# Deferring the copy of finished segment sums out of the shared PSUM bank in the edge-aggregation pipeline

A Trainium2 kernel in Tile, reviewed for correctness before it was run.

## The reference

~~~python
import numpy as np
import jax
import jax.numpy as jnp
def _softmax(x, axis=-1):
    return jax.nn.softmax(x, axis=axis)
def _gelu(x):
    return jax.nn.gelu(x, approximate=True)
def _silu(x):
    return jax.nn.silu(x)
def _sigmoid(x):
    return jax.nn.sigmoid(x)
def _layernorm(x, axis=-1, eps=1e-05):
    m = jnp.mean(x, axis=axis, keepdims=True)
    v = jnp.var(x, axis=axis, keepdims=True)
    return (x - m) / jnp.sqrt(v + eps)
def _scatter_add(tgt, idx, src, axis=0):
    return tgt.at[idx].add(src)
def _segment_sum(src, seg, n):
    return jax.ops.segment_sum(src, seg, n)
kernel_name = 'mk_gnn_resnorm_d1_gnn_r8_b42399'
def setup_inputs(seed: int=0):
    np.random.seed(seed)
    _w = jnp.asarray
    def _rec_inputs():
        import jax
        import jax.numpy as jnp
        _gk = jax.random.key(seed)
        x = -0.000202 + 1 * jax.random.normal(jax.random.fold_in(_gk, 1), (12500, 128), jnp.float32)
        _s = jax.random.randint(jax.random.fold_in(_gk, 2), (200000,), 0, 12500, jnp.int32)
        _d = jax.random.randint(jax.random.fold_in(_gk, 3), (200000,), 0, 12500, jnp.int32)
        _loop = jnp.arange(12500, dtype=jnp.int32)
        src = jnp.concatenate([_s, _d, _loop])
        dst = jnp.concatenate([_d, _s, _loop])
        _o = jnp.argsort(dst, stable=True)
        src = src[_o]
        dst = dst[_o]
        return (x, src, dst)
    x, src, dst = _rec_inputs()
    def _L0_gnn_setup():
        import jax, jax.numpy as jnp
        import numpy as np
        N_NODES = 6250
        N_EDGES = 100000
        IN_FEAT = 128
        OUT_FEAT = 128
        key = jax.random.key(seed)
        ks = jax.random.split(key, 9)
        s = 1.0 / np.sqrt(IN_FEAT)
        return {'x': jax.random.normal(ks[0], (N_NODES, IN_FEAT), dtype=jnp.float32), 'src': jax.random.randint(ks[1], (N_EDGES,), 0, N_NODES), 'dst': jax.random.randint(ks[2], (N_EDGES,), 0, N_NODES), 'W1': jax.random.uniform(ks[3], (IN_FEAT, OUT_FEAT), jnp.float32, -s, s), 'b1': jax.random.uniform(ks[4], (OUT_FEAT,), jnp.float32, -s, s), 'W2': jax.random.uniform(ks[5], (OUT_FEAT, 1), jnp.float32, -s, s), 'b2': jax.random.uniform(ks[6], (1,), jnp.float32, -s, s), 'W4': jax.random.uniform(ks[7], (IN_FEAT, OUT_FEAT), jnp.float32, -s, s), 'b4': jax.random.uniform(ks[8], (OUT_FEAT,), jnp.float32, -s, s)}
    _L0_gnn_all = _L0_gnn_setup()
    _L0_gnn_in = {k: v for k, v in _L0_gnn_all.items() if k in ('W1', 'b1', 'W2', 'b2', 'W4', 'b4')}
    del _L0_gnn_all
    return {'x': x, 'src': src, 'dst': dst, 'L0_gnn_W1': _L0_gnn_in['W1'], 'L0_gnn_b1': _L0_gnn_in['b1'], 'L0_gnn_W2': _L0_gnn_in['W2'], 'L0_gnn_b2': _L0_gnn_in['b2'], 'L0_gnn_W4': _L0_gnn_in['W4'], 'L0_gnn_b4': _L0_gnn_in['b4']}
def reference(x, src, dst, L0_gnn_W1, L0_gnn_b1, L0_gnn_W2, L0_gnn_b2, L0_gnn_W4, L0_gnn_b4):
    import jax
    import jax.numpy as jnp
    def _L0_gnn_ref(x, src, dst, W1, b1, W2, b2, W4, b4):
        import jax, jax.numpy as jnp
        import numpy as np
        N_NODES = 6250
        N_EDGES = 100000
        IN_FEAT = 128
        OUT_FEAT = 128
        n_nodes = x.shape[0]
        theta = x[dst] - x[src]
        w = jax.nn.sigmoid(jax.nn.relu(theta @ W1 + b1) @ W2 + b2)
        w_theta = w * theta
        agg = jax.ops.segment_sum(w_theta, dst, num_segments=n_nodes)
        indeg = jax.ops.segment_sum(jnp.ones((dst.shape[0], 1), x.dtype), dst, num_segments=n_nodes)
        return agg + indeg * (x @ W4 + b4)
    x = _layernorm(x + _L0_gnn_ref(x, src, dst, L0_gnn_W1, L0_gnn_b1, L0_gnn_W2, L0_gnn_b2, L0_gnn_W4, L0_gnn_b4), axis=-1)
    return x
_drawn_inputs = setup_inputs
def setup_inputs(seed=0):
    import zlib
    import numpy as np
    out = dict(_drawn_inputs(seed))
    spreads = {}
    factors = {'L0_gnn_b1': 26.638}
    for name, (base, spread) in spreads.items():
        noise = np.random.default_rng([zlib.crc32(name.encode()), seed]).standard_normal(out[name].shape)
        drawn = base * np.exp(spread * noise) if base else spread * noise
        out[name] = jnp.asarray(drawn.astype(out[name].dtype))
    for name, factor in factors.items():
        out[name] = (out[name] * factor).astype(out[name].dtype)
    return out
~~~

## The kernel before

This version passed the check below.

Parts that the change does not touch are left out, as marked.

~~~python
from contextlib import ExitStack, contextmanager
import concourse.bass as bass
import concourse.tile as tile
from concourse import mybir
from concourse.bass import IndirectOffsetOnAxis, ds
from concourse.masks import make_identity
from concourse._compat import with_exitstack
F32 = mybir.dt.float32
BF16 = mybir.dt.bfloat16
F16 = mybir.dt.float16
I32 = mybir.dt.int32
U16 = mybir.dt.uint16
AF = mybir.ActivationFunctionType
OP = mybir.AluOpType
AX = mybir.AxisListType
SP = mybir.EngineType.SP
IN_ORDER = {mybir.EngineType.PE, mybir.EngineType.DVE, mybir.EngineType.Activation}
P = 128
D = 128
K = 8
J = K // 2
KV = 4
BE = K * P
SUB = 2
SW = 56
HALF = 64
AW = 130
ZW = 2 * AW
G = 4
TC = 8
TG = 7
NZ = 6
NW = 4
AHEAD = 4
LEAD = 3
LB = 5
NH = 8
NX = NH // 2
FIRST = P // K
MORE = 10
PLAIN = FIRST + MORE
HS = 16
HR = 40
HT = 2
HB = 8
HX = HB + SUB
RG = 4
HK = HR * HS
HQ = HK // P
HOT = P * HT
LEADS = (0, 1, 2, 2, 3, 4, 5, 6, 6, 7)
NU = 4
BP = J * P
RW = BP + HK
NO = 3
NY = 3
W0 = 4
LISTS = 2
S2 = P // LISTS
CE = 1656
HL = CE // LISTS
WL = HL + 1
BL = BE // LISTS
BPL = BL // 2
HE = HS // LISTS
HKL = HR * HE
BIG = 1 << 14
AREA = 1 << 14
TOP = (1 << 23) + 63 * AREA
MOVES = 9
LOW = 9
UNIT = 2.0 ** -23
REL = HOT << LOW
NOT = P
EPS = 1e-5
# ... lines 76 to 89 left out
):
    nc = tc.nc
    N = x.shape[0]
    E = src.shape[0]
    E1 = PLAIN * BE
    NS = PLAIN - (E1 - E) // CE
    NF = PLAIN + (E - E1) // CE
    TAIL = E - E1 - (NF - PLAIN) * CE
    NK = NS // SUB
    JT = -(-TAIL // (2 * P))
# ... lines 100 to 104 left out
    n0 = len(chunks) * P * TC
    while n0 < N:
        t = max(1, (N - n0) // P)
        p_ = min(P, (N - n0) // t)
        chunks.append((n0, p_, t))
        n0 += p_ * t
    const = ctx.enter_context(tc.tile_pool(name="const", bufs=1))
    dram = ctx.enter_context(tc.tile_pool(name="dram", bufs=1, space=bass.MemoryType.DRAM))
    z = dram.tile([N, 2 * D], F32, name="z")
    u_d = dram.tile([N, D], F32, name="u_d")
    ep = ctx.enter_context(tc.tile_pool(name="edges", bufs=1))
    pp = ctx.enter_context(tc.tile_pool(name="placed", bufs=2))
    sets = [(s0, min(S2, NS - s0), min(S2, NF - s0)) for s0 in range(PLAIN, NS, S2)]
    placed = {0: (const.tile([P, K, PLAIN], I32, name="src0"),
                  const.tile([P, K, PLAIN], BF16, name="rel0"), None)}
# ... lines 120 to 127 left out
    def load(i):
        s0, n, full = sets[i]
        es = ep.tile([P, WL], I32, name="es")
        ed = ep.tile([P, WL], I32, name="ed")
        dp = ep.tile([P, 1], I32, name="dp")
# ... lines 133 to 150 left out
    of_buf = const.tile([P, HT * RG * HB * HS], F32, name="of")
    tabs = const.tile([P, HR, HT, D], F32, name="tabs")
# ... lines 153 to 171 left out
    wts = const.tile([P, 2, D], F32, name="wts")
# ... lines 173 to 177 left out
    wni = const.tile([P, 2, D], F32, name="wni")
# ... lines 179 to 182 left out
    for name, v in (("w2_r", W2), ("b4_r", b4)):
        rows[name] = const.tile([P, D], F32, name=name)
# ... lines 185 to 187 left out
    w2_c = const.tile([P, 1], F32, name="w2_c")
    nc.sync.dma_start(w2_c, W2)
    b2_c = const.tile([P, 1], F32, name="b2_c")
# ... lines 191 to 194 left out
    ident_b = const.tile([P, P], BF16, name="ident_b")
    iota_row = const.tile([P, P], F32, name="iota_row")
    nc.gpsimd.iota(iota_row, pattern=[[1, P]], base=0, channel_multiplier=0,
                   allow_small_or_imprecise_dtypes=True)
    iota_p = const.tile([P, 1], F32, name="iota_p")
    nc.gpsimd.iota(iota_p, pattern=[[0, 1]], base=0, channel_multiplier=1,
                   allow_small_or_imprecise_dtypes=True)
    lag = const.tile([P, HALF], F32, name="lag")
# ... lines 203 to 217 left out
    places = const.tile([P, 1 << LOW], I32, name="places")
    nc.gpsimd.iota(places, pattern=[[1, 1 << LOW]], base=0, channel_multiplier=0)
    nc.vector.tensor_scalar(places, places, 1 << 29, None, op0=OP.bitwise_or)
    eps_c = const.tile([P, 1], F32, name="eps_c")
    nc.vector.memset(eps_c, EPS)
    ones_r = const.tile([1, P], F32, name="ones_r")
    nc.vector.memset(ones_r, 1.0)
    cps = ctx.enter_context(tc.tile_pool(name="ps_c", bufs=1, space=bass.MemoryType.PSUM))
    fix = cps.tile([P, 512], F32, name="fix")
# ... lines 227 to 230 left out
    own_f = const.tile([P, D], F32, name="own_f")
    gate = fix[:, 2 * P - 2 * K:2 * P].rearrange("p (i k) -> p i k", k=K)
    w2_f = w2_r.rearrange("p (o m) -> p o m", o=1)
    oh_all = const.tile([P, NO * RW], F32, name="oh")
    assert NO * BE <= NO * RW
    at_first = const.tile([P, PLAIN // SUB], F32, name="at_first")
    y2_buf = [const.tile([P, D], F32, name=f"y2{i}") for i in range(2 * NY)]
# ... lines 238 to 241 left out
    away = const.tile([P, 1], F32, name="away")
    mine = const.tile([P, 1], F32, name="mine")
    def constants():
        nc.vector.tensor_copy(ident_b, ident)
        nc.vector.tensor_scalar_mul(wneg, wts[:, 0, :], -1.0)
        nc.scalar.activation(fix[:, :HALF], iota_row[:, :HALF], AF.Copy)
        nc.scalar.activation(w2_b, w2_r, AF.Copy)
        half = const.tile([P, 1], F32, name="half")
        nc.vector.tensor_scalar(half, iota_p, float(HALF), -float(HALF), op0=OP.is_ge, op1=OP.mult)
# ... lines 251 to 256 left out
        nodes = const.tile([P, HT], F32, name="nodes")
        node_c = const.tile([P, 1], F32, name="node_c")
        nc.vector.tensor_scalar(node_c, iota_p, float(HT), None, op0=OP.mult)
        nc.vector.tensor_scalar(nodes, iota_row[:, :HT], node_c, -1.0, op0=OP.add, op1=OP.mult)
        most = const.tile([P, 1], F32, name="most")
        nc.vector.memset(most, float(SW + HKL))
        return nodes, most
    xw_buf = [const.tile([P, D], F32, name=f"xw{i}") for i in range(5)]
    u_buf = [const.tile([P, D], F32, name=f"u{i}") for i in range(3)]
    for t in xw_buf + u_buf:
        nc.vector.memset(t, 0.0)
    wxh_buf = [const.tile([P, HQ, AW], F32, name=f"wxh{i}") for i in range(3)]
# ... lines 269 to 271 left out
    xT_all = const.tile([P, HX, HK], F32, name="xT")
# ... lines 273 to 279 left out
    hot_src = const.tile([P, NU, RG * HB * HS], F16, name="hot_src")
    hots = {}
    zbuf = [const.tile([P, K, ZW], F32, name=f"zbuf{i}") for i in range(NZ)]
# ... lines 283 to 297 left out
    stage = [t[:, :, :2 * D] for t in zbuf[NX:]]
    stage.append(xT_flat[:, HX * HK - 2 * BE:].rearrange("p (k d) -> p k d", k=K))
    assert late_at + NS <= HX * HK - 2 * BE
    for i in range(NX, NZ):
# ... lines 302 to 304 left out
    def gather(s, eighth=None, behind=None):
# ... lines 306 to 309 left out
        for k in ks:
            if gathers:
                rest = nc.gpsimd.engine_nop()
                tc.add_manual_dep(
                    rest.ins, gathers[-1].ins.name,
                    mybir.DependencyInfo(mybir.DependencyClass.NoSync, mybir.DependencyReason.DATA),
                    reason="between two gathers")
                gathers.append(rest)
            ins = nc.gpsimd.indirect_dma_start(
                out=rows_of(s)[:, k, :], out_offset=None, in_=z if s >= NH else x,
# ... lines 320 to 322 left out
            if s < NH and 0 <= at < len(table_steps):
                waits.append((table_steps[at], mybir.DependencyClass.Sync))
            if behind is not None:
                waits.append((behind, mybir.DependencyClass.Sync))
            for other, kind in waits:
                tc.add_manual_dep(
                    ins.ins, other.ins.name,
                    mybir.DependencyInfo(kind, mybir.DependencyReason.DATA), reason="gathers' pace")
            gathers.append(ins)
    base_f = early(NS)[0:1, :]
    first_c = xT_flat[:, late_at:late_at + NS]
    first_b = const.tile([1, NS], I32, name="first_b")
    step_c = const.tile([P, NK], F32, name="step_c")
    nc.vector.memset(step_c[:, 0:1], 0.0)
    NB = 12
    bad = const.tile([P, 8 + NB * len(sets)], F32, name="bad")
    nc.vector.memset(bad, 0.0)
    def bases(c0, c1, ps):
# ... lines 341 to 344 left out
        pb = ps.tile([P, P * G], F32, name="pxa")[:, :c1 - c0]
# ... lines 346 to 373 left out
    def first_turned(t, ps):
        n = t.shape[0]
        f = turn_f[:n]
        nc.scalar.activation(f, t, AF.Copy)
        pt = ps.tile([P, P * G], F32, name="pxa")[:, :n]
        nc.tensor.transpose(pt, f, ident[:n, :n])
        return pt.rearrange("p (s k) -> p k s", k=K)
    def place_first_src(s0, m, ps, t):
        return nc.scalar.activation(placed[0][0][:, :, s0:s0 + m], first_turned(t, ps), AF.Copy)
    def place_first_dst(s0, m, ps, t):
        pt = first_turned(t, ps)
# ... lines 385 to 388 left out
        nc.vector.tensor_tensor(o, pt, spread_k(first_c), op=OP.subtract)
        nc.scalar.activation(placed[0][1][:, :, s0:s0 + m], o, AF.Copy)
        check(o, SW)
    def place(i, scratch, es, ed, dp):
# ... lines 393 to 397 left out
        c = ep.tile([P, 24], F32, name="col")
# ... lines 399 to 408 left out
        t = ep.tile([P, WL], F32, name="et")
        nc.scalar.activation(t[:, :HL], ed[:, :HL], AF.Identity, scale=float(BIG), bias=c[:, 0:1])
        left = ep.tile([P, WL], F32, name="ew")
# ... lines 412 to 416 left out
        C = -(-HL // 2)
        for j in range(2):
            at = slice(j * C, min(j * C + C, HL))
            m = at.stop - at.start
            step = ep.tile([P, C], F32, name="st")[:, :m]
            v.tensor_sub(step, ed[:, at.start + 1:at.stop + 1], ed[:, at])
            q = ep.tile([P, P * G], F32, name="eq")[:, :m]
# ... lines 424 to 434 left out
        key = ep.tile([P, WL], F32, name="ed")
# ... lines 436 to 447 left out
        was = ep.tile([P, WL], F32, name="es")
        v.tensor_scalar(was.bitcast(I32), turn, (HR - 1) << 23, None, op0=OP.bitwise_xor)
        yield "k"
        tops = ep.tile([P, WL], F32, name="ed")[:, :HKL].rearrange("p (r e) -> p r e", e=HE)
# ... lines 452 to 462 left out
        free = ep.tile([P, WL], F32, name="ew")
# ... lines 464 to 467 left out
        hd = ep.tile([P, P * G], F32, name="eq").bitcast(BF16)
# ... lines 469 to 480 left out
        hrel = pp.tile([P, S2, HQ], BF16, name="hrel")
        for q0 in range(0, HQ, G):
# ... lines 483 to 488 left out
            for at in (slice(h * S2, (h + 1) * S2) for h in range(LISTS)):
                nc.scalar.activation(hrel[at, :, q0:q0 + n_q].rearrange("p j q -> p q j"), pt[at, :, at],
                                     AF.Copy)
        hot_s = dram.tile([HR // RG, S2, LISTS, RG * HE], F16, name=f"hot_s{i}")
        rows_d = dram.tile([S2, RW], BF16, name=f"off_d{i}")
# ... lines 494 to 501 left out
        w = ep.tile([P, WL], I32, name="ed")
        NC = 4
        C = -(-WL // NC)
        assert 3 * C <= WL - HKL // 2 and 2 * HKL <= WL - HKL // 2
        for j in range(NC):
            at = slice(j * C, min(j * C + C, WL))
            m = at.stop - at.start
            pw = ep.tile([P, 2 * C + 1], F32, name="sc")
# ... lines 510 to 544 left out
        for r in range(MOVES):
            m = 1 << r
            u = ep.tile([P, WL], I32, name="ew" if r % 2 else "et")
            bit = ep.tile([P, WL], I32, name="ed" if r else "ew")
# ... lines 549 to 553 left out
        to = ep.tile([P, WL], I32, name="ed")[:, :BL]
# ... lines 555 to 557 left out
        off = ep.tile([P, P * G], F32, name="eq").bitcast(BF16)[:, :BPL]
# ... lines 559 to 562 left out
        t = ep.tile([P, WL], F32, name="ew")
        nc.scalar.activation(t[:, :BPL], to[:, :, 0], AF.Identity, bias=c[:, 1:2])
        v.tensor_scalar(t[:, BPL:BL], to[:, :, 1], float(NOT), None, op0=OP.is_ge)
        src_i = pp.tile([P, K, S2], I32, name="src_i")
        rel = pp.tile([P, K, S2], BF16, name="rel")
        low = ep.tile([P, WL], I32, name="es")[:, :BL]
        v.tensor_scalar(low, w[:, :BL], BIG - 1, None, op0=OP.bitwise_and)
        f = low.bitcast(F32)
        nc.scalar.activation(f, low, AF.Copy)
        ends = f.rearrange("p (e h) -> p h e", h=2)
        for e, to in ((ends, src_i), (t[:, :BL].rearrange("p (h e) -> p h e", h=2), rel)):
# ... lines 574 to 579 left out
            for h in range(2):
                nc.scalar.activation(
                    to[:, h], pt[:, h].rearrange("p k (l s) -> p l k s", l=LISTS), AF.Copy)
        placed[s0] = src_i, rel, rows_d
    with tc.manual_schedule(engines={SP}), tc.tile_pool(name="work", bufs=2) as wp, tc.tile_pool(
        name="ps_y", bufs=2, space=bass.MemoryType.PSUM
    ) as ps_y, tc.tile_pool(
        name="ps_l", bufs=1, space=bass.MemoryType.PSUM
    ) as ps_l:
        parts, blocks = {}, {}
        batch = []
        ready = []
        xTs = []
        def next_xT():
            xTs.append(xT_buf[len(xTs) % len(xT_buf)])
            return xTs[-1]
        turn_y = [0]
        def y_tile():
# ... lines 598 to 600 left out
            return ps_y.tile([P, G, D], F32, name="y")
        def bank(name="pxa"):
            return ps_l.tile([P, P * G], F32, name=name)
# ... lines 604 to 609 left out
        def table_chunk(c, xt):
# ... lines 611 to 613 left out
            for g0 in range(0, m, G):
# ... lines 615 to 617 left out
                for j in range(g):
                    pe = nc.tensor.transpose(px[:, j, :np_], xt[:np_, g0 + j, :], ident[:np_, :np_])
                table_steps.append(pe)
                xT = next_xT()
                nc.scalar.activation(xT[:, :g, :np_], px[:, :g, :np_], AF.Copy)
                py = y_tile()[:np_, :g]
                pu = ps_l.tile([P, G, D], F32, name="pd")[:np_, :g]
# ... lines 625 to 631 left out
                for j in range(g):
                    pe = nc.tensor.matmul(pu[:, j, :], xT[:, j, :np_], wts[:, 1, :],
                                          start=False, stop=j == g - 1)
                table_steps.append(pe)
                nc.scalar.activation(zt[:np_, at, :D], py, AF.Copy)
                nc.scalar.activation(us[:np_, at, :], pu, AF.Copy)
            act = nc.scalar.activation(zt[:np_, :m, D:], xt[:np_, :m, :], AF.Copy)
            for to, t in ((z, zt), (u_d, us)):
                nc.sync.dma_start(
# ... lines 641 to 648 left out
        def load_block(b):
            xw = xw_buf[b % len(xw_buf)]
            blocks[b] = {"first": [], "xw": xw}
            y2 = blocks[b]["y2"] = y2_buf[b % NY]
            y2b = blocks[b]["y2b"] = y2_buf[NY + b % NY] if b * SUB >= PLAIN else y2
            x2 = blocks[b]["x2"] = y2 if b >= W0 else x2_buf[b]
            for h in range(SUB):
                first = nc.values_load(
                    first_b[0:1, b * SUB + h:b * SUB + h + 1], engines=[SP], min_val=0, max_val=N - SW,
                    skip_runtime_bounds_check_because="first_b is at most N - SW")
                blocks[b]["first"].append(first)
                nc.sync.dma_start(xw[h * HALF:h * HALF + SW, :], x[ds(first, SW), :])
                rows = z[ds(first, SW), :D] if b >= W0 else x[ds(first, SW), :]
                to = y2b if h and b * SUB >= PLAIN else x2
                nc.sync.dma_start(to[h * HALF:h * HALF + SW, :], rows)
            if b * SUB >= PLAIN:
                (_, _, rows_d), i = set_of(b * SUB)
                to_all = wp.tile([P, RW], BF16, name="to_all")
                for h in range(SUB):
                    nc.sync.dma_start(
                        to_all[h * HALF:(h + 1) * HALF, :],
                        rows_d[i + h:i + h + 1, :].to_broadcast([HALF, RW]))
                blocks[b]["to_all"] = to_all
        def load_u(b):
            u = blocks[b]["u"] = u_buf[b % len(u_buf)]
            for h, first in enumerate(blocks[b]["first"]):
                nc.sync.dma_start(u[h * HALF:h * HALF + SW, :], u_d[ds(first, SW), :])
        xwT = early(P)
        def window(b):
            d = blocks[b]
            pw = bank()
            nc.tensor.transpose(pw[:, :P], d["x2"], ident)
            nc.scalar.activation(xwT, pw[:, :P], AF.Copy)
            pw = bank()
            nc.tensor.matmul(pw[:, :D], xwT, wts[:, 0, :], start=True, stop=True)
            for h in range(SUB):
                at = slice(h * HALF, h * HALF + SW)
                nc.scalar.activation(d["y2"][at], pw[at, :D], AF.Copy)
        def plain_oh(b):
            return oh_all[:, b % NO * BE:(b % NO + 1) * BE]
# ... lines 689 to 695 left out
        def place_one_hots():
            turned = const.tile([P, 1], F32, name="turned")
# ... lines 698 to 702 left out
        def one_hot(s, halves=(0, 1)):
# ... lines 704 to 716 left out
            if 0 in halves:
                newest_act[0] = nc.scalar.activation(
                    oh, blocks[b]["to_all"], AF.Abs, scale=mine, bias=away)
            if 1 in halves:
                newest_act[0] = nc.scalar.activation(oh, oh, AF.Relu, scale=-1.0, bias=1.0)
                for i in range(SUB):
                    parts[s + i] = {"oh": oh[i * HALF:(i + 1) * HALF]}
        def y_of(s):
            b, h = divmod(s, SUB)
            return blocks[b]["y2b" if h else "y2"][h * HALF:(h + 1) * HALF, :]
        def spread_y(s):
            d = parts[s]
            d["y"] = []
            for k0 in range(0, K, J):
                y = y_tile() if s < PLAIN - 1 else ps_y.tile([P, G, D], F32, name="y")
                d["y"].append(y)
                if s < NH:
                    px = bank().rearrange("p (k e) -> p k e", e=P)
                    for j in range(J):
                        nc.tensor.transpose(px[:, j, :], rows_of(s)[:, k0 + j, :], ident)
                    xT = next_xT()
                    nc.scalar.activation(xT, px[:, :J, :], AF.Copy)
                    for j in range(J):
                        nc.tensor.matmul(y[:, j, :], xT[:, j, :], wneg, start=j == 0, stop=False,
# ... lines 741 to 745 left out
        def one_hot_w(s):
            (_, rel, _), i = set_of(s)
            parts[s]["ow"] = []
            for k0 in range(0, K if s < PLAIN else J, J):
                ow = wp.tile([P, J, HALF], F32, name="ow", bufs=6)
                nc.vector.tensor_tensor(
                    ow, iota_f.to_broadcast([P, J, HALF]),
                    rel[:, k0:k0 + J, i:i + 1].to_broadcast([P, J, HALF]), op=OP.is_equal)
                parts[s]["ow"].append(ow)
        asks = [0]
        def ask(s, behind):
# ... lines 757 to 760 left out
        def logits(s):
            zs = rows_of(s)
            lg = parts[s]["lg"] = wp.tile([P, K, 1], F32, name="lg")
# ... lines 764 to 786 left out
        def gate_sums(s):
# ... lines 788 to 791 left out
            if s >= PLAIN:
                (_, rel, _), i = set_of(s)
                nc.scalar.activation(wx[:, J:, D + 1:], rel[:, J:, i:i + 1], AF.Copy)
        def scale_rows(s, tiles):
            wx = own_of(s)
            for i, k in enumerate(tiles):
                last = nc.scalar.activation(wx[:, k, :D], wx[:, k, :D], AF.Copy, scale=wx[:, k, D:D + 1])
                if i % 2:
                    ask(s, last)
# ... lines 801 to 815 left out
        for g, lead in enumerate(LEADS):
            for at in range(PLAIN - lead, NS, HB):
                fetches.append((max(at, PLAIN), g, min(at + HB, NS)))
        fetches.sort()
        fetches = [(*f, i) for i, f in enumerate(fetches)]
        EP = RG * HS
        def hot_load(f):
            i0, g, i1, i = f
            a = i0
            while a < i1:
                (hot_s, _, n), j = hot_set(a)
                m = min(i1 - a, n - j)
# ... lines 828 to 839 left out
        def hot_products(f):
# ... lines 841 to 844 left out
            pd = ps_l.tile([P, G, P], F32, name="pd").rearrange("p g e -> p (g e)")[:, :w]
# ... lines 846 to 851 left out
        def hot_out(f, pd):
# ... lines 853 to 856 left out
            a = i0
            while a < i1:
                j = (a - PLAIN) % HX
                m = min(i1 - a, HX - j)
                nc.scalar.activation(to[:, j:j + m, q, :, x:x + RG * HE], pd[:, a - i0:a - i0 + m], AF.Copy)
                a += m
        def tables():
# ... lines 864 to 872 left out
        def products_ahead(s, t):
            if t < NS:
                y = ps_y.tile([P, G, D], F32, name="y")
# ... lines 876 to 919 left out
        def hot_weights(s):
            wx = parts[s]["wxh"]
            for q in range(HQ):
                last = nc.scalar.activation(wx[:, q, :D], hot_x(s, q), AF.Copy, scale=wx[:, q, D:D + 1])
            ask(s, last)
            (_, hrel, _), j = hot_set(s)
            owh = parts[s]["owh"] = wp.tile([P, HQ, HALF], F32, name="owh", bufs=3)
# ... lines 927 to 929 left out
        def shift(b):
            sh = blocks[b]["sh"] = wp.tile([P, HALF], F32, name="sh")
# ... lines 932 to 936 left out
        bank_a = ps_l.tile([P, P * G], F32, name="pa")
        def sums_of(s):
            b, h = divmod(s, SUB)
            return bank_a[h * HALF:(h + 1) * HALF, b % 2 * AW:b % 2 * AW + AW]
        def rows_in(s):
            h = s % SUB
            return slice(h * HALF, (h + 1) * HALF)
# ... lines 944 to 948 left out
        def last_terms_of(s):
            d = parts.pop(s)
            terms = []
            if s < PLAIN:
                terms += [(d["ow"][1][:, k, :], own_of(s)[:, J + k, :]) for k in range(J)]
            else:
                terms += [(d["owh"][:, q, :], d["wxh"][:, q, :]) for q in range(HQ)]
            if s:
                at = rows_in(s - 1)
                terms.append((blocks[s // SUB]["sh"][at], blocks[(s - 1) // SUB]["a"][at]))
            return terms
        def add_up(s, t):
            both = []
            if s is not None:
                terms = terms_of(s)
                both.append([(sums_of(s), *x, i == 0, False) for i, x in enumerate(terms)])
            if t is not None:
                terms = last_terms_of(t)
                both.append([(sums_of(t), *x, False, i == len(terms) - 1) for i, x in enumerate(terms)])
            for i in range(max(len(x) for x in both)):
                for x in both:
                    if i < len(x):
                        to, one, w, first, last = x[i]
                        newest[0] = nc.tensor.matmul(to, one, w, start=first, stop=last)
            if t is not None:
                b, h = divmod(t, SUB)
                if h == 0:
                    blocks[b]["a"] = wp.tile([P, AW], F32, name="a", bufs=3)
                nc.scalar.activation(blocks[b]["a"][rows_in(t)], sums_of(t), AF.Copy)
        def own(b):
            d = blocks[b]
            a = d["a"]
            plain = b * SUB < PLAIN
            sw = wp.tile([P, 2], F32, name="sw")
            nc.scalar.activation(sw, a[:, D:], AF.Copy, bias=1.0)
            newest_act[0] = nc.scalar.activation(own_f, d["xw"], AF.Copy, scale=sw[:, 0:1])
            d["deg"] = a[:, D + 1:] if plain else sw[:, 1:]
        rooted = []
        minus = const.tile([P, LB], F32, name="minus")
        nc.vector.memset(minus, -0.5)
        def root():
            for sd, mv, of in rooted:
                m = len(of)
                ready.extend((first, vb, mv[:, j, 0:1], sd[:, j:j + 1])
                             for j, (first, vb) in enumerate(of))
            rooted.clear()
        def normalize(b):
            root()
            d = blocks[b]
            mine = own_f
            nc.vector.tensor_sub(mine, mine, d["a"][:, :D])
            if not batch:
                batch.append((wp.tile([P, LB, 2], F32, name="mv"), []))
            mv, of = batch[0]
            i = len(of)
            v = wp.tile([P, D], F32, name="v", bufs=LB + 1)
            nc.vector.scalar_tensor_tensor(
                v, d["u"], d["deg"], mine, op0=OP.mult, op1=OP.add)
            st = wp.tile([P, nc.vector.BN_STATS_DIM], F32, name="st")
            nc.vector.bn_stats(st, v)
            nc.vector.bn_aggr(mv[:, i, :], st)
            of.append((d["first"], v))
            left = NK - 1 - b
            if len(of) == LB or left < 3:
                m = len(of)
                sd = wp.tile([P, LB], F32, name="sd")
                for p in (
# ... lines 1016 to 1018 left out
                    tc.add_manual_dep(
                        p.ins, gathers[-1].ins.name,
                        mybir.DependencyInfo(mybir.DependencyClass.NoSync, mybir.DependencyReason.DATA),
                        reason="between two gathers")
                    gathers.append(p)
                rooted.append((sd, mv, of))
                batch.clear()
            if left < 3:
                root()
            for _ in range(min(1 if left >= 12 else 3, len(ready))):
                first, vb, mean, rstd = ready.pop(0)
                o = wp.tile([P, D], F32, name="o", bufs=2)
                nc.vector.tensor_scalar(o, vb, mean, rstd, op0=OP.subtract, op1=OP.mult)
# ... lines 1032 to 1038 left out
        def chunk():
            c = len(done)
            xts.extend(table_load(i) for i in range(len(xts), min(c + 3, len(chunks))))
            done.append(table_chunk(c, xts[c]))
        first = place_first_src(0, FIRST, ps_l, src_f)
        gathered = [0]
        def gather_first():
            while gathered[0] < AHEAD and (gathered[0] + 1) * len(chunks) <= (len(done) + 1) * NH:
                gather(gathered[0])
                gathered[0] += 1
# ... lines 1049 to 1063 left out
        def advance(kinds, n=1):
            for _ in range(n):
# ... lines 1066 to 1068 left out
                if steps[1] is None:
                    steps[0] = None
        while len(done) < len(chunks):
            chunk()
            gather_first()
# ... lines 1074 to 1094 left out
        def spend(kinds, most=NS):
            while most and credit[0] > 0 and steps[0] is not None and steps[1] in kinds:
                credit[0] -= cost[steps[1]]
                advance(kinds)
                most -= 1
        def early_part(s):
            b, h = divmod(s, SUB)
            if s == NH:
                tables()
            credit[0] = min(credit[0] + 8.0, 8.0) if s < PLAIN - 5 else 400.0
            spend("kc" if s < NH else "kcbsnmp")
            if s == PLAIN - 4:
                credit[0] = 400.0
                spend("kcbsnmzp")
                assert steps[0] is None
                credit[0] = 0.0
            now = 2 * (s - (PLAIN - 9))
            due = fetches[now:now + 2] if 0 <= now < len(LEADS) else []
            for f in due + [f for f in rest_of if max(f[0] - 5, PLAIN - 3) == s]:
                hot_load(f)
            if h == 0:
                fetch(b + 2)
                if b + 1 < W0:
                    window(b + 1)
                if b:
                    load_u(b - 1)
            if h == 1:
                load_dst((s + 3) // SUB)
            asks[0] = 0
            if s + AHEAD < NH:
                gather(s + AHEAD)
            if s:
                add_up(s - 1, s - 2 if s > 1 else None)
            one_hot_w(s)
            logits(s)
            if s + 1 < PLAIN:
                spread_y(s + 1)
            else:
                products_ahead(NS, PLAIN)
                products_ahead(PLAIN, PLAIN + 1)
            gate_sums(s)
            weigh(s)
            if s + 2 < PLAIN and h == 0:
                one_hot(s + 2)
            if h == 0:
                shift(b)
            if h and b:
                own(b - 1)
            if h == 0 and b > 1:
                normalize(b - 2)
            for f in due:
                hot_tiles(f)
                hot_out(f, hot_products(f))
            if tiled:
                f = tiled.pop()
                opened.append((f, hot_products(f)))
            if opened:
                hot_out(*opened.pop())
            now = due_at(s, 3)
            for f in now[:-1]:
                hot_tiles(f)
                hot_out(f, hot_products(f))
            for f in now[-1:]:
                hot_tiles(f)
                if s == PLAIN - 1:
                    opened.append((f, hot_products(f)))
                else:
                    tiled.append(f)
            if s + 2 >= PLAIN:
                one_hot(PLAIN + 2 * h)
        for s in range(PLAIN):
            early_part(s)
        load_u(PLAIN // SUB - 1)
        normalize(PLAIN // SUB - 2)
        add_up(PLAIN - 1, PLAIN - 2)
        add_up(None, PLAIN - 1)
        own(PLAIN // SUB - 1)
        normalize(PLAIN // SUB - 1)
        def part(s):
            b, h = divmod(s, SUB)
            asks[0] = 0
            credit[0] = min(credit[0] + (3.3 if s < PLAIN + S2 else 2.85), 6.0)
            if s in turns:
                edges[s + 3] = turns[s], load(turns[s])
            if s in edges:
                i, loaded = edges.pop(s)
                assert steps[0] is None
                steps[:] = place(i, lambda: bank("last"), *loaded), "k"
            for f in rest_of:
                if f[0] - 5 == s:
                    hot_load(f)
            if h == 0:
                fetch(b + 2)
                if b - 1 in blocks and "u" not in blocks[b - 1]:
                    load_u(b - 1)
            ended = h == 1 and PLAIN // SUB <= b - 1 < NK
            closed = h == 0 and PLAIN // SUB <= b - 2 < NK
            if opened:
                hot_out(*opened.pop())
            now = due_at(s, 3)
            if now:
                hot_tiles(now[0])
            if s < NS:
                logits(s)
            if PLAIN <= s - 1 < NS:
                add_up(s - 1, s - 2 if s - 2 >= PLAIN else None)
            if s == NS:
                add_up(None, NS - 1)
            if s < NS:
                hot_logits(s)
            if now:
                opened.append((now[0], hot_products(now[0])))
            if s < NS:
                open_gate(s)
                gate_sums(s)
            if s < NS:
                weigh_rest(s, 0)
                hot_gate(s)
                weigh(s)
                hot_weights(s)
                one_hot_w(s)
                if now[1:]:
                    hot_out(*opened.pop())
                    hot_tiles(now[1])
                weigh_rest(s, 1)
                advance("p")
                products_ahead(s + 1, s + 2)
                if now[1:]:
                    opened.append((now[1], hot_products(now[1])))
            if ended and s < NS:
                own(b - 1)
            if h == 0 and s + 4 < NS:
                one_hot(s + 4, (0,))
            if h == 0 and s < NS:
                shift(b)
            if h == 1 and s + 3 < NS:
                one_hot(s + 3, (1,))
            if closed:
                normalize(b - 2)
            if s == NS:
                own(NK - 1)
                normalize(NK - 1)
            ask(s, newest_act[0])
            spend("kcbsnmz")
        with tc.manual_schedule(engines=IN_ORDER):
            for s in range(PLAIN, NS + 1):
                part(s)
    bad_i = const.tile([P, 1], I32, name="bad_i")
    with tc.tile_pool(name="post_ps", bufs=1, space=bass.MemoryType.PSUM) as pps:
        one = const.tile([P, 1], F32, name="one")
        nc.vector.tensor_reduce(one, bad, AX.X, OP.max)
        pb = pps.tile([P, P], F32, name="pb2")
        nc.tensor.transpose(pb, one.to_broadcast([P, P]), ident)
        nc.vector.tensor_reduce(one, pb, AX.X, OP.max)
        nc.vector.tensor_scalar(bad_i, one, 0.0, None, op0=OP.is_gt)
# ... lines 1250 to 1252 left out
def any_dst(tc, x, out, src, dst, wneg, wts, b1, W2, b2_c, b4, b4_r, ident, iota_row, iota_p, eps_c):
    nc = tc.nc
    N = x.shape[0]
    E = src.shape[0]
    NT = -(-N // P)
    NF = N // P
    NR = (NT + 1) * P
    groups = [(t, min(TG, NF - t), P) for t in range(0, NF, TG)]
    if N % P:
        groups.append((NF, 1, N % P))
    with tc.tile_pool(name="g_dram", bufs=1, space=bass.MemoryType.DRAM) as dram:
        z = dram.tile([NR, 2 * D], F32, name="z")
        acc = dram.tile([NR, AW], F32, name="acc")
        with tc.tile_pool(name="g_pre", bufs=1) as ep:
            ZW = 3 * AW
            zero = ep.tile([P, ZW], F32, name="zero")
# ... lines 1269 to 1276 left out
        with tc.tile_pool(name="g_tab", bufs=2) as tp, tc.tile_pool(
            name="g_tab_ps", bufs=2, space=bass.MemoryType.PSUM
        ) as tps:
            for t0, nt, n in groups:
                xs = tp.tile([P, TG, D], F32, name="gx")
# ... lines 1282 to 1286 left out
                ny = tp.tile([P, TG, D], F32, name="gny")
                for j in range(nt):
                    px = tps.tile([P, P], F32, name="gpx")
                    nc.tensor.transpose(px[:, :n], xs[:n, j, :], ident[:n, :n])
                    xT = tp.tile([P, P], F32, name="gxT")
                    nc.scalar.activation(xT[:, :n], px[:, :n], AF.Copy)
                    py = tps.tile([P, D], F32, name="gpy")
                    nc.tensor.matmul(py[:n], xT[:, :n], wneg, start=True, stop=True)
                    nc.scalar.activation(ny[:n, j, :], py[:n], AF.Copy)
                nc.sync.dma_start(rows[:, :, :D], ny[:n, :nt, :])
        with tc.tile_pool(name="gen1", bufs=1) as g1, tc.tile_pool(
            name="gen", bufs=2
        ) as gp, tc.tile_pool(name="gen_ps", bufs=2, space=bass.MemoryType.PSUM) as gps:
            lower = g1.tile([P, P], F32, name="lower")
            nc.vector.tensor_scalar(lower, iota_row, iota_p, None, op0=OP.is_lt)
            spare = g1.tile([P, 1], F32, name="spare")
            nc.vector.tensor_scalar(spare, iota_p, float(N), None, op0=OP.add)
            b1_r = g1.tile([P, D], F32, name="b1_r")
            w2_r = g1.tile([P, D], F32, name="w2_r")
# ... lines 1306 to 1308 left out
            def block(e0, n_k, n_p):
                n_e = n_k * n_p
                si = gp.tile([P, K], I32, name="gsi")
                di = gp.tile([P, K], I32, name="gdi")
# ... lines 1313 to 1316 left out
                df = gp.tile([P, K], F32, name="gdf")
                nc.vector.tensor_copy(df[:n_p, :n_k], di[:n_p, :n_k])
                for k, n in enumerate([n_p] * n_k):
                    zs = gp.tile([P, 2 * D], F32, name="gzs")
                    zd = gp.tile([P, 2 * D], F32, name="gzd")
# ... lines 1322 to 1325 left out
                    h = gp.tile([P, D], F32, name="gh")
                    nc.vector.tensor_sub(h[:n], zs[:n, :D], zd[:n, :D])
                    nc.vector.tensor_add(h[:n], h[:n], b1_r[:n])
                    hs = gp.tile([P, D], F32, name="ghs")
                    lg = gp.tile([P, 1], F32, name="glg")
                    nc.vector.scalar_tensor_tensor(
                        hs[:n], h[:n], 0.0, w2_r[:n], op0=OP.max, op1=OP.mult, accum_out=lg[:n])
                    m = gp.tile([P, AW], F32, name="gm")
# ... lines 1334 to 1337 left out
                    pd = gps.tile([P, P], F32, name="gpd")
                    nc.tensor.transpose(pd[:, :n], df[:n, k:k + 1].to_broadcast([n, P]),
                                        ident[:n, :n])
                    same = gp.tile([P, P], F32, name="gsame")
                    nc.vector.tensor_scalar(same[:n, :n], pd[:n, :n], df[:n, k:k + 1], None,
                                            op0=OP.is_equal)
                    pm = gps.tile([P, AW], F32, name="gpm")
                    nc.tensor.matmul(pm[:n], same[:n, :n], m[:n], start=True, stop=True)
                    a = gp.tile([P, AW], F32, name="ga")
                    nc.scalar.activation(a[:n], pm[:n], AF.Copy)
                    e = gp.tile([P, P], F32, name="ge")
                    c = gp.tile([P, 4], F32, name="gc")
# ... lines 1350 to 1355 left out
                    to = gp.tile([P, 1], I32, name="gto")
# ... lines 1357 to 1367 left out
        with tc.tile_pool(name="g_fin", bufs=2) as fp, tc.tile_pool(
            name="g_fin_ps", bufs=2, space=bass.MemoryType.PSUM
        ) as fps:
            for t0, nt, n in groups:
                for j in range(nt):
                    r0 = (t0 + j) * P
                    a = fp.tile([P, AW], F32, name="fa")
                    nc.sync.dma_start(a[:n], acc[r0:r0 + n, :])
                    xs = fp.tile([P, D], F32, name="fx")
                    nc.sync.dma_start(xs[:n], x[r0:r0 + n, :])
                    px = fps.tile([P, P], F32, name="fpx")
                    nc.tensor.transpose(px[:, :n], xs[:n], ident[:n, :n])
                    xT = fp.tile([P, P], F32, name="fxT")
                    nc.scalar.activation(xT[:, :n], px[:, :n], AF.Copy)
                    py = fps.tile([P, D], F32, name="fpy")
                    nc.tensor.matmul(py[:n], xT[:, :n], wts[:, 1, :], start=True, stop=True)
                    u = fp.tile([P, D], F32, name="fu")
                    nc.vector.tensor_add(u[:n], py[:n], b4_r[:n])
                    sw = fp.tile([P, 1], F32, name="fsw")
                    nc.vector.tensor_scalar(sw[:n], a[:n, D:D + 1], 1.0, None, op0=OP.add)
                    v = fp.tile([P, D], F32, name="fv")
# ... lines 1389 to 1392 left out
                    st = fp.tile([P, nc.vector.BN_STATS_DIM], F32, name="fst")
                    nc.vector.bn_stats(st[:n], v[:n])
                    mv = fp.tile([P, 2], F32, name="fmv")
                    nc.vector.bn_aggr(mv[:n], st[:n])
                    sd = fp.tile([P, 1], F32, name="fsd")
                    nc.scalar.activation(sd[:n], mv[:n, 1:2], AF.Sqrt, bias=eps_c[:n])
                    nc.vector.reciprocal(sd[:n], sd[:n])
                    o = fp.tile([P, D], F32, name="fo")
# ... lines 1401 to 1403 left out
_INS = ['x', 'src', 'dst', 'L0_gnn_W1', 'L0_gnn_b1', 'L0_gnn_W2', 'L0_gnn_b2', 'L0_gnn_W4', 'L0_gnn_b4']
def kernel(**inputs):
# ... lines 1406 to 1410 left out
    for name in _INS:
        a = _np.ascontiguousarray(inputs[name])
        arrays[f"in_{name}_dram"] = a
        args.append(nc.dram_tensor(f"in_{name}_dram", a.shape, mybir.dt.from_np(a.dtype), kind="ExternalInput").ap())
    shape = tuple(inputs['x'].shape)
    args.append(nc.dram_tensor("out_0_dram", shape, F32, kind="ExternalOutput").ap())
# ... lines 1417 to 1421 left out
~~~

## The change

Each sub-block's sums accumulate in `bank_a` and are then copied by the Activation engine into the block's SBUF tile `a`. Previously that copy was issued right behind the matmuls in `add_up`, so the in-order Activation queue could stall on them. The new version records finished sub-blocks in `summed` and issues their copies from `copy_sums()`. In the steady loop this comes after the row-scaling work, so that the queue has useful work while the tensor engine finishes.

~~~diff
--- before.py
+++ after.py
@@ -973,9 +973,14 @@
             if t is not None:
                 b, h = divmod(t, SUB)
                 if h == 0:
                     blocks[b]["a"] = wp.tile([P, AW], F32, name="a", bufs=3)
-                nc.scalar.activation(blocks[b]["a"][rows_in(t)], sums_of(t), AF.Copy)
+                summed.append(t)
+        summed = []
+        def copy_sums():
+            while summed:
+                t = summed.pop(0)
+                nc.scalar.activation(blocks[t // SUB]["a"][rows_in(t)], sums_of(t), AF.Copy)
         def own(b):
             d = blocks[b]
             a = d["a"]
             plain = b * SUB < PLAIN
@@ -1124,8 +1129,9 @@
             if s + AHEAD < NH:
                 gather(s + AHEAD)
             if s:
                 add_up(s - 1, s - 2 if s > 1 else None)
+                copy_sums()
             one_hot_w(s)
             logits(s)
             if s + 1 < PLAIN:
                 spread_y(s + 1)
@@ -1166,9 +1172,11 @@
             early_part(s)
         load_u(PLAIN // SUB - 1)
         normalize(PLAIN // SUB - 2)
         add_up(PLAIN - 1, PLAIN - 2)
+        copy_sums()
         add_up(None, PLAIN - 1)
+        copy_sums()
         own(PLAIN // SUB - 1)
         normalize(PLAIN // SUB - 1)
         def part(s):
             b, h = divmod(s, SUB)
@@ -1216,12 +1224,14 @@
                 if now[1:]:
                     hot_out(*opened.pop())
                     hot_tiles(now[1])
                 weigh_rest(s, 1)
+                copy_sums()
                 advance("p")
                 products_ahead(s + 1, s + 2)
                 if now[1:]:
                     opened.append((now[1], hot_products(now[1])))
+            copy_sums()
             if ended and s < NS:
                 own(b - 1)
             if h == 0 and s + 4 < NS:
                 one_hot(s + 4, (0,))
~~~

## The check

The check is the build for the chip, then a run in the instruction-level simulator with its race detector on. The run must end, and the outputs must be finite and agree with the reference within bounds. The ways it can end:

A. it passes
B. a data race: two accesses to the same memory (SBUF, PSUM or DRAM) that nothing orders, a PSUM bank conflict among them
C. a semaphore race: a wait that different increments can meet, or an increment or clear that is not ordered with a wait and can change what the wait sees
D. deadlock or hang: instructions wait on each other for ever, whether the build finds the cycle, the simulator stops, or the run times out
E. NaN or inf turns up in an output or on the way
F. wrong values: finite, but they differ from the reference by more than the check allows
G. a read of memory that was never written or still holds another tile's data, or an access out of bounds
H. the build refuses the kernel: no space, an operand or instruction that the hardware rules do not allow, or a check of the builder such as low-precision accumulation
I. the chip stops the program with an error

## The review, before the run

**What moved.** `add_up(s, t)` now ends with `summed.append(t)`. The write of `blocks[b]["a"][rows_in(t)]` happens only when `copy_sums()` runs. Every reader of `a` must therefore come after a `copy_sums()` in program order. Tile orders a read only behind writes already issued, and `IN_ORDER` fixes the PE, DVE and Activation streams.

**Readers of `a`.**
- `own(b)` reads `a[:, D:]`.
- `normalize(b)` reads `d["a"][:, :D]` and uses `deg`.
- `last_terms_of(s)` reads `blocks[(s - 1) // SUB]["a"][at]`, the carry from sub-block s-1. A later `add_up` therefore consumes the copy made for an earlier one.

**Counts.** E = 412500, PLAIN = 26 and E1 = 26624. The remainder 385876 over CE = 1656 rounds up to 234, so NS = 260 and NK = 130.

**Early phase: safe.** `early_part` calls `copy_sums()` right after `add_up(s - 1, s - 2 ...)`. The drain after the loop is `add_up(PLAIN - 1, PLAIN - 2)`, `copy_sums()`, `add_up(None, PLAIN - 1)`, `copy_sums()`. The carry of sub-block 24 is in SBUF before the terms of 25 read it.

**Steady phase, s = 28 to 259: safe.** Part 28 runs `add_up(27, 26)`, whose carry from 25 was copied in the drain. Sub-block 26 is then copied after `weigh_rest(s, 1)`. Part 29's `add_up(28, 27)` reads the carry of 26, copied one part earlier. `own(b - 1)` in odd parts follows both `copy_sums()` calls.

**Last part, s = NS = 260: least trust.**
1. `if PLAIN <= s - 1 < NS:` gives `add_up(259, 258)`. Since 258 = 129·2 + 0, h is 0, and `blocks[129]["a"] = wp.tile(...)` makes a new tile. 258 goes into `summed`, and nothing is written to the tile.
2. `if s == NS:` immediately calls `add_up(None, 259)`. `last_terms_of(259)` adds the term (`blocks[129]["sh"][0:64]`, `blocks[129]["a"][0:64]`), because (259-1)//2 = 129 and `rows_in(258)` is the low half.
3. The `if s < NS:` block, with its `copy_sums()`, is skipped. The outer `copy_sums()` writes rows 0 to 63 only after that matmul.

So the carry matmul reads a tile that has no earlier write. The old code had the copy of 258 at the end of the first `add_up`. The early drain received a `copy_sums()` between its two `add_up` calls, but this twin of it did not.

Tag `a` has `bufs=3`, so the slot that 129 would take last held block 126. The bytes read belong to an earlier tile, and the new tile's first write comes later in program order. Tile adds no wait that could repair this, since it sees only a write after a read. The simulator should refuse the read. If it did not, stale sums would enter the last sub-block's rows.

**Other checks.**
- PSUM reuse: `sums_of(t)` is reused by t+4, long after its copy.
- Written bits: s-1 and t = s-2 have opposite parity, so they occupy different 64-partition halves. The Trainium skill's PSUM page says a starting matmul clears bits per bank and quadrant without touching data. The delayed copy still sees finished sums.
- Bank conflict: `bank_a` is one tile, so Tile orders the Activation read against later matmuls.
- Slots: `a(b)` has its last reader in part 2b+4, and `a(b+3)` is first written in part 2b+8. There is no slot cycle.
- Order of definitions: `summed` is bound after `add_up` is defined but before any call.
- Semaphores are all generated by Tile, and no DMA changed.
- Shapes and dtypes of the copy are unchanged.

The remaining doubt is whether the builder rejects the read before the write, or the simulator does.

Chances: A 2%, B 2%, C 1%, D 4%, E 4%, F 7%, G 71%, H 8%, I 1%.

Forecast: G

## The result

The version read memory that it had not written, or went out of bounds.

~~~text
RuntimeError: Attempt to read data for sbuf tensor a_35317 (id: 1963) accessed memory that's potentially conflicting with
  - a_34797 (line 976, id: 1921)
~~~

## The repair

A later version passed the same check. Against the failing version:

~~~diff
--- before.py
+++ after.py
@@ -1201,18 +1201,19 @@
                 hot_out(*opened.pop())
             now = due_at(s, 3)
             if now:
                 hot_tiles(now[0])
             if s < NS:
                 logits(s)
             if PLAIN <= s - 1 < NS:
                 add_up(s - 1, s - 2 if s - 2 >= PLAIN else None)
             if s == NS:
+                copy_sums()
                 add_up(None, NS - 1)
             if s < NS:
                 hot_logits(s)
             if now:
                 opened.append((now[0], hot_products(now[0])))
             if s < NS:
                 open_gate(s)
                 gate_sums(s)
             if s < NS:
~~~

## Why

In the code as printed, `copy_sums()` became the only place that writes `blocks[b]["a"]`. `add_up` now ends with `summed.append(t)`, but `last_terms_of(s)` still reads that tile inside a later `add_up`, through `blocks[(s - 1) // SUB]["a"][at]`. A `copy_sums()` must therefore stand between the `add_up` that finishes sub-block t and the one that finishes t + 1.

In the main loop the copy comes later in the same part, and the next `add_up` comes one part later. The last part breaks that pattern, because it calls `add_up` twice. With E = 412500, PLAIN = 26 and CE = 1656, NS is 260 and NK is 130. `part(260)` then does the following.

1. `add_up(s - 1, s - 2 if s - 2 >= PLAIN else None)` runs as `add_up(259, 258)`. Sub-block 258 is (b, h) = (129, 0), so `blocks[b]["a"] = wp.tile([P, AW], F32, name="a", bufs=3)` makes a new tile. Its copy is only queued.
2. `add_up(None, NS - 1)` finishes 259. Its last term reads `blocks[129]["a"]` at `rows_in(258)`, partitions 0 to 63. No write to this tile has been issued.
3. The `if s < NS:` block is skipped. The outer `copy_sums()` then writes those rows, after the matmul that needed them.

Tile orders a read behind the writes already issued, and here there were none. It can only hold the late copy behind the matmul.

The message fits this. The read tile is `a_35317`, and the bytes belong to `a_34797`, given with line 976. Counting from the hunk header `+973,14`, line 976 is the `wp.tile` line for `a`. So the new tile's bytes still counted as those of an earlier tile of the same tag. With `bufs=3` used in rotation that would be block 126's. The message does not name the block.

The repair is one line: `copy_sums()` before `add_up(None, NS - 1)`. It copies 258's sums into `blocks[129]["a"]` before the carry matmul is issued, so the read has a write to wait for. It is the same order as in the drain after the early loop, where `copy_sums()` stands between `add_up(PLAIN - 1, PLAIN - 2)` and `add_up(None, PLAIN - 1)`. This cures the fault and does not merely silence the check, since the carry now reads the sums that belong to it. The outer `copy_sums()` still serves sub-block 259 before `own(NK - 1)`.

The calls in `early_part`, in the drain and after `weigh_rest(s, 1)` have nothing to do with the fault. The repaired version keeps them unchanged and passes.

The tool text does not name the instruction that read. That it is the carry matmul of 259 follows from the code and from a repair that touches only that place. How large the error would have been had the read gone through was not run.

## On a chip

Yes, by the code: the carry matmul would read whatever the slot held, probably an old block's sums, and the correct copy would land only afterwards. Through `sh` this would put wrong finite values into rows of the last sub-block wherever the shift selects a row, with nothing to raise an error. Not run on a chip, and the lines that build `sh` are not printed.

## The review in hindsight

The forecast was right. The deciding step was to work the last part separately: at s = 260 both `add_up` calls run back to back, 258 has h = 0 and so makes a new tile, and no `copy_sums()` stands between them. The review also noted that the `if s < NS:` block with its `copy_sums()` is skipped; that call stands after the second `add_up`, so it would have come too late in any case. Comparing this with the early drain, which had a `copy_sums()` between the two corresponding calls, showed the missing line, and the repair adds exactly that line.

The review also predicted that the bytes would belong to an earlier tile of tag `a`, which the message confirms. That the earlier tile is block 126's remains an inference from `bufs=3`.

## What to carry to other kernels

When a write is taken out of a helper and deferred to a flush call, list every reader of the written buffer, including readers inside the same helper, and find the flush before each one. Work the last trip and the drains by hand: calls one trip apart in the steady loop can stand back to back there, and a flush under a guard such as `if s < NS:` may not run there. Tile cannot order a read behind a write that the code issues later.
